# Expert row padding moved from behind each expert's tokens to in front of them, with the step-to-row table, counts and gather offsets reworked

A Trainium2 kernel in raw Bass, reviewed for correctness before it was run.

## The reference

~~~python
import numpy as np
import jax
import jax.numpy as jnp
def _softmax(x, axis=-1):
    return jax.nn.softmax(x, axis=axis)
def _gelu(x):
    return jax.nn.gelu(x, approximate=True)
def _silu(x):
    return jax.nn.silu(x)
def _sigmoid(x):
    return jax.nn.sigmoid(x)
def _layernorm(x, axis=-1, eps=1e-05):
    m = jnp.mean(x, axis=axis, keepdims=True)
    v = jnp.var(x, axis=axis, keepdims=True)
    return (x - m) / jnp.sqrt(v + eps)
def _scatter_add(tgt, idx, src, axis=0):
    return tgt.at[idx].add(src)
def _segment_sum(src, seg, n):
    return jax.ops.segment_sum(src, seg, n)
kernel_name = 'mk_adaln_d1_jaxref_r4_f8030c'
def setup_inputs(seed: int=0):
    np.random.seed(seed)
    _w = jnp.asarray
    def _L0_attn_setup():
        import jax, jax.numpy as jnp
        import numpy as np
        BATCH, SEQ, D_MODEL, D_STATE = (4, 1024, 512, 256)
        key = jax.random.key(seed)
        kx, kb, kc = jax.random.split(key, 3)
        x = jax.random.normal(kx, (BATCH, SEQ, D_MODEL), dtype=jnp.float32)
        B = jax.random.normal(kb, (D_STATE, D_MODEL), dtype=jnp.float32) * 0.01
        C = jax.random.normal(kc, (D_MODEL, D_STATE), dtype=jnp.float32) * 0.01
        D = jnp.zeros((D_MODEL,), dtype=jnp.float32)
        return {'x': x, 'B': B, 'C': C, 'D': D}
    _L0_attn_in = _L0_attn_setup()
    def _L0_ffn_setup():
        import jax, jax.numpy as jnp
        import numpy as np
        E = 8
        K = 2
        DIM = 512
        INTER = 352
        N_SHARED = 2
        STD = 0.02
        key = jax.random.key(seed)
        ks = jax.random.split(key, 9)
        B, S = (2, 512)
        return {'x': jax.random.normal(ks[0], (B, S, DIM), dtype=jnp.float32), 'gate_w': jax.random.normal(ks[1], (E, DIM), dtype=jnp.float32) * STD, 'router_bias': jnp.zeros((E,), dtype=jnp.float32), 'W1': jax.random.normal(ks[2], (E, DIM, INTER), dtype=jnp.float32) * STD, 'W3': jax.random.normal(ks[3], (E, DIM, INTER), dtype=jnp.float32) * STD, 'W2': jax.random.normal(ks[4], (E, INTER, DIM), dtype=jnp.float32) * STD, 'sw1': jax.random.normal(ks[5], (N_SHARED * INTER, DIM), dtype=jnp.float32) * STD, 'sw3': jax.random.normal(ks[6], (N_SHARED * INTER, DIM), dtype=jnp.float32) * STD, 'sw2': jax.random.normal(ks[7], (DIM, N_SHARED * INTER), dtype=jnp.float32) * STD}
    _L0_ffn_in = _L0_ffn_setup()
    _L0_c = _w((lambda *s: np.random.randn(*s).astype(np.float32) * 0.05)(1, 512))
    _L0_wmod = _w((lambda *s: np.random.randn(*s).astype(np.float32) * 0.05)(512, 6 * 512) * 512 ** (-0.5))
    _d = {'L0_attn_x': _L0_attn_in['x'], 'L0_attn_B': _L0_attn_in['B'], 'L0_attn_C': _L0_attn_in['C'], 'L0_attn_D': _L0_attn_in['D'], 'L0_ffn_gate_w': _L0_ffn_in['gate_w'], 'L0_ffn_router_bias': _L0_ffn_in['router_bias'], 'L0_ffn_W1': _L0_ffn_in['W1'], 'L0_ffn_W3': _L0_ffn_in['W3'], 'L0_ffn_W2': _L0_ffn_in['W2'], 'L0_ffn_sw1': _L0_ffn_in['sw1'], 'L0_ffn_sw3': _L0_ffn_in['sw3'], 'L0_ffn_sw2': _L0_ffn_in['sw2'], 'L0_c': _L0_c, 'L0_wmod': _L0_wmod}
    _x0 = _d['L0_attn_x']
    _d['L0_attn_x'] = jax.random.normal(jax.random.fold_in(jax.random.key(seed), 1), (1, 2048, 512), dtype=_x0.dtype)
    del _x0
    return _d
def reference(L0_attn_x, L0_attn_B, L0_attn_C, L0_attn_D, L0_ffn_gate_w, L0_ffn_router_bias, L0_ffn_W1, L0_ffn_W3, L0_ffn_W2, L0_ffn_sw1, L0_ffn_sw3, L0_ffn_sw2, L0_c, L0_wmod):
    def _L0_attn_ref(x, B, C, D):
        import jax, jax.numpy as jnp
        import numpy as np
        BATCH, SEQ, D_MODEL, D_STATE = (4, 1024, 512, 256)
        state = jnp.tanh(jnp.einsum('bsd,nd->bsn', x, B))
        return jnp.einsum('bsn,dn->bsd', state, C) + D * x
    def _L0_ffn_ref(x, gate_w, router_bias, W1, W3, W2, sw1, sw3, sw2):
        import jax, jax.numpy as jnp
        import numpy as np
        E = 8
        K = 2
        DIM = 512
        INTER = 352
        N_SHARED = 2
        STD = 0.02
        B, S, D = x.shape
        X = x.reshape(-1, D)
        T = X.shape[0]
        logits = jnp.einsum('td,ed->te', X, gate_w)
        scores = jax.nn.sigmoid(logits)
        sel = scores + router_bias[None, :]
        _, idx = jax.lax.top_k(sel, K)
        w = jnp.take_along_axis(scores, idx, axis=1)
        w = w / jnp.clip(jnp.sum(w, axis=-1, keepdims=True), 1e-12)
        gate_full = jnp.zeros((T, E), dtype=w.dtype).at[jnp.arange(T)[:, None], idx].set(w)
        h1 = jnp.einsum('td,edh->eth', X, W1)
        h3 = jnp.einsum('td,edh->eth', X, W3)
        y = jnp.einsum('eth,ehd->etd', jax.nn.silu(h1) * h3, W2)
        out = jnp.einsum('etd,te->td', y, gate_full)
        shared = jnp.einsum('th,dh->td', jax.nn.silu(jnp.einsum('td,hd->th', X, sw1)) * jnp.einsum('td,hd->th', X, sw3), sw2)
        out = out + shared
        return out.reshape(B, S, D)
    x = L0_attn_x
    mod = (_silu(L0_c) @ L0_wmod).reshape(L0_c.shape[0], 6, 1, -1)
    sa, ca, ga, sb, cb, gb = (mod[:, 0], mod[:, 1], mod[:, 2], mod[:, 3], mod[:, 4], mod[:, 5])
    ga = (2 * (ga >= 0) - 1) * jnp.maximum(jnp.abs(ga), 0.25)
    gb = (2 * (gb >= 0) - 1) * jnp.maximum(jnp.abs(gb), 0.25)
    h = _layernorm(x, axis=-1) * (1 + ca) + sa
    x = x + ga * _L0_attn_ref(h, L0_attn_B, L0_attn_C, L0_attn_D)
    h = _layernorm(x, axis=-1) * (1 + cb) + sb
    x = x + gb * _L0_ffn_ref(h, L0_ffn_gate_w, L0_ffn_router_bias, L0_ffn_W1, L0_ffn_W3, L0_ffn_W2, L0_ffn_sw1, L0_ffn_sw3, L0_ffn_sw2)
    return x
_drawn_inputs = setup_inputs
def setup_inputs(seed=0):
    import zlib
    import numpy as np
    out = dict(_drawn_inputs(seed))
    spreads = {'L0_attn_D': (0.0, 0.325), 'L0_ffn_router_bias': (0.0, 0.8)}
    factors = {'L0_attn_B': 6.532,
     'L0_attn_C': 6.521,
     'L0_ffn_gate_w': 8.0,
     'L0_ffn_W1': 7.96,
     'L0_ffn_W3': 7.806,
     'L0_ffn_W2': 7.794,
     'L0_ffn_sw1': 3.999,
     'L0_ffn_sw3': 3.911,
     'L0_ffn_sw2': 3.904}
    for name, (base, spread) in spreads.items():
        noise = np.random.default_rng([zlib.crc32(name.encode()), seed]).standard_normal(out[name].shape)
        drawn = base * np.exp(spread * noise) if base else spread * noise
        out[name] = jnp.asarray(drawn.astype(out[name].dtype))
    for name, factor in factors.items():
        out[name] = (out[name] * factor).astype(out[name].dtype)
    return out
~~~

## The kernel before

This version passed the check below.

Parts that the change does not touch are left out, as marked.

~~~python
from contextlib import ExitStack
import concourse.bass as bass
from concourse import mybir
F32 = mybir.dt.float32
F32R = mybir.dt.float32r
BF16 = mybir.dt.bfloat16
I32 = mybir.dt.int32
U32 = mybir.dt.uint32
ALU = mybir.AluOpType
ACT = mybir.ActivationFunctionType
AX = mybir.AxisListType
P = 128
T, D, N, F, E = 2048, 512, 256, 352, 8
KD, KN = D // P, N // P
NT = T // P
NP = NT // 2
KF = -(-F // P)
FP = KF * P
UP = 2 * F
WSZ = KD * UP + KF * D
WDN = KD * UP
PIECES = [(0, WDN // 2), (WDN // 2, WDN), (WDN, WSZ)]
NW = len(PIECES)
SMAX = 2 * T // P + E
SMIN = 2 * T // P
R = T + P
PAD_ACT = 3
KR, KM, KB = 12, 6, 9
SHARED_A, SHARED_B = E + 1, E
EPS = 1e-5
BIG = 3.0e38
_sizes = [("ident", P), ("tri", P), ("ones", P), ("io", 2 * E), ("io8", 2 * E), ("eoff", E),
          ("steps", SMAX), ("thr", NT), ("even", SMAX // 2), ("jseq", E + 2), ("jseq0", E + 2),
          ("par", E + 4)]
COL, _at = {}, 0
for _n, _s in _sizes:
    COL[_n] = (_at, _at + _s)
    _at += _s
CW = _at
TB_ROW, TB_OFF = 0, SMAX
TB_NEED = TB_OFF + SMAX + 1
TB_ORDER = TB_NEED + SMAX + 1
TB_FIN = TB_ORDER + E + 2
TB_N = TB_FIN + E + 2
TB_ITERS = TB_N + E
TB_JEND = TB_ITERS + 1
TB_PAR = TB_ITERS + 2
TBW = TB_PAR + E + 4
def build(nc, x, ccol, wmod, bt, ct, dvec, gwt, rb, w_all, consts, out):
    hs = nc.dram_tensor("hs_rows", (T, D), F32, kind="Internal").ap()
    xs = nc.dram_tensor("xs_rows", (E * R + P, D), F32, kind="Internal").ap()
    ys = nc.dram_tensor("ys_rows", (SMAX * P, D), F32, kind="Internal").ap()
    with ExitStack() as ctx:
        def sb(name, shape, dt=F32):
            return ctx.enter_context(nc.sbuf_tensor(name, shape, dt))
        def sem(name):
            return ctx.enter_context(nc.semaphore(name))
        bank = [ctx.enter_context(nc.psum_tensor(f"bank{i}", [P, 512], F32)) for i in range(8)]
        cst = sb("cst", [P, CW])
        def const(name):
            return cst[:, COL[name][0]:COL[name][1]]
        ident = const("ident")
        tri_b = sb("tri_b", [P, P], BF16)
        ones_b = sb("ones_b", [P, P], BF16)
# ... lines 65 to 108 left out
        mask = sb("mask", [P, 2, E], BF16)
        rbase = sb("rbase", [P, E])
        idx4 = [sb(f"idx4{b}", [P, 4], U32) for b in range(2)]
        sw = sb("sw", [P, 2, NT])
        den = sb("den", [P, NT])
        wts = sb("wts", [P, NT, 2])
        pos = sb("pos", [P, NT, 2])
        nE = sb("nE", [P, E])
        idx = [[sb(f"idx{j}{k}", [P, 1], U32) for k in range(2)] for j in range(2)]
        tr = sb("tr", [1, SMAX])
        ev = sb("ev", [1, SMAX // 2])
        ti = sb("ti", [1, TBW], I32)
        tl = sb("tl", [P, E])
        cum = sb("cum", [P, E])
        base = sb("base", [P, E])
        ne = sb("ne", [1, E])
        rmt = sb("rmt", [1, E])
        ordn = sb("ordn", [1, E])
        tq = sb("tq", [1, SMAX + 1])
        tqi = sb("tqi", [1, SMAX + 1], I32)
        xah, xal = sb("xah", [P, 2, D], F32R), sb("xal", [P, 2, D], F32R)
        xbh = thi[:, :, :].rearrange("p a b -> p (a b)").rearrange("p (b d) -> p b d", b=2)
        xbl = tlo[:, :, :].rearrange("p a b -> p (a b)").rearrange("p (b d) -> p b d", b=2)
        s1 = sb("s1", [P, F])
        gbuf = sb("gbuf", [P, FP])
        gth, gtl = sb("gth", [P, FP], F32R), sb("gtl", [P, FP], F32R)
        big3 = sb("big3", [P, SMAX * E + 8])
        xin = h2
        ybuf = tmpa
        hrow = [mods[:, 0:2, :], tmpa[:, :, :]]
        btr = xtf[:, :, :].rearrange("p b d -> p (b d)").rearrange("p (k n) -> p k n", k=KD)
        cga = h2
        dbc = st[:, :, :].rearrange("p k n -> p (k n)")
# ... lines 142 to 176 left out
        s_xa, s_xb, s_xd = sem("s_xa"), sem("s_xb"), sem("s_xd")
        s_at = sem("s_at")
        s_x1 = sem("s_x1")
        s_u = sem("s_u")
        s_h2 = sem("s_h2")
        s_nat = sem("s_nat")
        s_h2T = sem("s_h2T")
        s_xtf = sem("s_xtf")
        s_gate = sem("s_gate")
        s_sc = sem("s_sc")
        s_rt = sem("s_rt")
        s_hrow = [sem("s_hrow"), sem("s_hrow_last")]
        s_w2g = sem("s_w2g")
        s_scat = sem("s_scat")
        s_rank = sem("s_rank")
        s_cnt, s_row, s_tab = sem("s_cnt"), sem("s_row"), sem("s_tab")
        s_pad, s_pad_act = sem("s_pad"), sem("s_pad_act")
        w_hi, w_raw, w_ready = [sem(f"w_hi{k}") for k in range(NW)], sem("w_raw"), sem("w_ready")
        q = {}
        for sec in "ASC":
            for n in ("xt", "xhi", "xlo", "up", "silu", "g", "gt", "ghi", "glo", "dn", "y", "idx"):
                q[sec, n] = sem(f"{n}_{sec}")
            q[sec, "xin"] = [sem(f"xin{j}_{sec}") for j in range(2)]
            q[sec, "ydma"] = [sem(f"ydma{j}_{sec}") for j in range(2)]
        s_gath = [sem(f"s_gath{j}") for j in range(2)]
        s_c2, s_c3, s_c4 = sem("s_c2"), sem("s_c3"), sem("s_c4")
        block = ctx.enter_context(nc.Block())
        WM = [1, 0, 2, 4, 3, 5]
        def iterations(eng, body, first=0):
            for it in range(first, 5):
                body(it, it, it)
            with eng.Fori(5, NP) as it:
                body(it, 5, NP - 1)
            for it in range(NP, NP + 4):
                body(it, it, it)
        at = [0]
        def value(eng, v):
            if isinstance(v, int):
                return v
            at[0] += 1
            reg = eng.alloc_register(f"value{at[0]}")
            eng.reg_mov(reg, v)
            return reg
        def pairs_of_b(eng):
            return eng.value_load(ti[0:1, TB_ITERS:TB_ITERS + 1], min_val=NP - 2, max_val=SMAX // 2 - 2) + 2
        def is_last(lo):
            return int(lo == NP + 2)
        def live(lag, lo, hi):
            return lo - lag >= 0 and hi - lag < NP
        def pad(eng, first, end, done):
            eng.wait_ge(s_cnt, 1)
            for e in range(first, end):
                n = eng.value_load(ti[0:1, TB_N + e:TB_N + e + 1], min_val=0, max_val=T)
                eng.dma_start(xs[bass.ds(n + e * R, P), :], zrow[:, :]).then_inc(done, 16)
        def steps(eng, iters, step):
            for i in range(2):
                for j in range(2):
                    step(i, j, None, i + j == 0)
            with eng.Fori(2, iters) as i:
                for j in range(2):
                    step(i, j, None, False)
            for c in range(2):
                for j in range(2):
                    step(iters + c, j, c, False)
            with eng.Fori(2, NP - 1) as c:
                for j in range(2):
                    step(iters + c, j, c, False)
            for j in range(2):
                step(iters + (NP - 1), j, NP - 1, j == 1)
        @block.sync
        def _(sp):
# ... lines 248 to 261 left out
            sp.dma_start(btr, bt).then_inc(l_attn, 16)
            sp.dma_start(dbc, dvec.to_broadcast([P, D])).then_inc(l_attn, 16)
            sp.dma_start(cga[:, :, :], ct).then_inc(l_attn, 16)
            for i in range(3, 6):
                piece(i)
            sp.wait_ge(s_mod, 4)
            for k, (a, b) in enumerate(PIECES):
                sp.dma_start(raw[:, a:b], w_all[SHARED_A * P:(SHARED_A + 1) * P, a:b]).then_inc(l_w0[k], 16)
            tiles(1)
            sp.dma_start(gw[:, :, :], gwt).then_inc(l_gate, 16)
            sp.dma_start(rbias[:, :], rb.to_broadcast([P, E])).then_inc(l_gate, 16)
            sp.wait_ge(pchain, 3)
            sp.dma_start(ys[SMIN * P:, :].rearrange("(s p) d -> p s d", p=P),
                         zrow[:, :].unsqueeze(1).to_broadcast([P, SMAX - SMIN, D])).then_inc(s_pad, 16)
            sp.dma_start(xs[E * R:, :], zrow[:, :]).then_inc(s_pad, 16)
            sp.wait_ge(s_mod, 6)
            for g in range(2, 4):
                tiles(g)
            def body(it, lo, hi):
                if live(3, lo, hi):
                    p = it - 3
                    left = value(sp, p * 64)
                    sp.wait_ge(s_nat, p * 16 + 16)
                    if is_last(lo):
                        sp.wait_ge(s_xd, NP)
                    elif lo > 3:
                        sp.wait_ge(s_scat, left)
                    sp.dma_start(hrow[is_last(lo)], hs[bass.ds(p * 2 * P, 2 * P), :].rearrange("(b p) d -> p b d", p=P)
                                 ).then_inc(s_hrow[is_last(lo)], 16)
                if live(2, lo, hi):
                    p = it - 2
                    sp.wait_ge(s_h2, p * 2 + 2)
                    sp.dma_start(hs[bass.ds(p * 2 * P, 2 * P), :].rearrange("(b p) d -> p b d", p=P),
                                 h2[:, :, :]).then_inc(s_nat, 16)
            sp.wait_ge(s_a12, 3)
            sp.wait_ge(s_colT, 1)
            iterations(sp, body)
            def load(src, j, row):
                sp.dma_start(xin[:, j, :], src[bass.ds(row, P), :]).then_inc(q["S", "xin"][j], 16)
            pad(sp, 0, E - PAD_ACT, s_pad)
            sp.wait_ge(s_pad, 16 * (E - PAD_ACT + 2))
            sp.wait_ge(s_pad_act, 16 * PAD_ACT)
            sp.wait_ge(s_scat, 64 * NP)
            sp.wait_ge(s_row, 1)
            def row_of(n):
                return sp.value_load(ti[0:1, bass.ds(n + TB_ROW, 1)], min_val=0, max_val=E * R)
            sp.wait_ge(s_h2T, NP)
            for j in range(2):
                load(xs, j, row_of(j))
            sp.wait_ge(s_tab, 1)
            iters = pairs_of_b(sp)
            def next_b(i, j):
                row = row_of(i * 2 + (j + 3))
                sp.wait_ge(q["S", "xt"], i * 2 + (j + 2))
                load(xs, 1 - j, row)
            def next_c(i, j, tile):
                sp.wait_ge(q["S", "xt"], i * 2 + (j + 2))
                load(hs, 1 - j, tile * P)
            def store_y(i, j):
                sp.wait_ge(q["S", "y"], i * 2 + (j + 1))
                sp.dma_start(ys[bass.ds(i * (2 * P) + j * P, P), :], ybuf[:, j, :]).then_inc(q["S", "ydma"][j], 16)
            def store_out(c, j):
                sp.wait_ge(s_c4, c * 2 + (j + 1))
                sp.dma_start(out[bass.ds(c * (2 * P) + j * P, P), :], ybuf[:, j, :]).then_inc(q["C", "ydma"][j], 16)
            sp.wait_ge(q["S", "xt"], 1)
            load(xs, 0, row_of(2))
            next_b(0, 0)
            next_b(0, 1)
# ... lines 330 to 356 left out
        def _(pool):
            pool.memset(eps_t[:, :], EPS).then_inc(pchain, 1)
            pool.memset(mhalf[:, :], -0.5).then_inc(pchain, 1)
            pool.memset(zrow[:, :], 0.0).then_inc(pchain, 1)
            pool.wait_ge(pchain, 3)
            def fetch(row, off, slot_free):
                pool.dma_start(raw[:, :], w_all[bass.ds(row * P, P), :]).then_inc(w_raw, 16)
                slot_free()
                for k, (a, b) in enumerate(PIECES):
                    pool.dma_start(whi[:, bass.ds(off + a, b - a)], w_all[bass.ds(row * P, P), a:b],
                                   max_dma_last_dim=8192).then_inc(w_hi[k], 16)
            def low(n, off, pieces=range(NW)):
                raw_there, hi_there = value(pool, n * 16), value(pool, n * 16)
                for k in pieces:
# ... lines 371 to 375 left out
                    pool.tensor_tensor(wlo[:, bass.ds(off + a, b - a)], raw[:, a:b],
                                       whi[:, bass.ds(off + a, b - a)].bitcast(F32), ALU.subtract).then_inc(w_ready, 1)
            def with_d(it, lo, hi):
                if live(1, lo, hi):
# ... lines 380 to 391 left out
            def body(it, lo, hi):
# ... lines 393 to 414 left out
                def scatter():
                    p = it - 3
                    landed, known = value(pool, p * 16 + 16), value(pool, p * KR + KR)
                    pool.wait_ge(s_fold, 1)
                    pool.wait_ge(s_hrow[is_last(lo)], 16 if is_last(lo) else landed)
                    pool.wait_ge(s_rt, known)
                    for j in range(2):
                        for k in range(2):
                            pool.indirect_dma_start(
                                xs[:, :], bass.IndirectOffsetOnAxis(ap=idx4[is_last(lo)][:, 2 * j + k:2 * j + k + 1],
                                                              axis=0),
                                hrow[is_last(lo)][:, j, :], None).then_inc(s_scat, 16)
                if live(3, lo, hi) and is_last(lo):
                    scatter()
# ... lines 429 to 451 left out
            def table(at, low_, high_):
                return pool.value_load(ti[0:1, bass.ds(at, 1)], min_val=low_, max_val=high_)
            pool.wait_ge(s_tab, 1)
            for j in range(2):
                pool.wait_ge(q["S", "xin"][j], 16)
# ... lines 457 to 468 left out
            stored = value(pool, iters * 16)
            pool.wait_ge(s_tab, 1)
            for j in range(2):
                pool.wait_ge(q["S", "ydma"][j], stored)
            def gather(i, j, first):
                known, used = value(pool, i * 4 + (2 * j + 2)), None if first else value(pool, i * 2 + (j - 1))
                pool.wait_ge(s_tab, 1)
                pool.wait_ge(q["C", "idx"], known)
                if not first:
# ... lines 478 to 488 left out
        def _(act):
# ... lines 490 to 505 left out
            def body(it, lo, hi):
# ... lines 507 to 518 left out
                if live(3, lo, hi):
# ... lines 520 to 529 left out
                    act.wait_ge(s_gate, p + 1)
                    act.activation(sc[:, bass.ds(p * 2, 2), :],
                                   bank[7][:, 0:2 * E].rearrange("p (b e) -> p b e", b=2),
                                   ACT.Sigmoid).then_inc(s_sc, 1)
# ... lines 534 to 536 left out
                if live(1, lo, hi):
                    p = it - 1
                    act.wait_ge(s_stp, p + 1)
                    if lo > 1:
                        act.wait_ge(s_slo, p)
                    else:
                        act.wait_ge(s_fold, 1)
                        act.wait_ge(s_a12, 1)
                    for n in range(KN):
                        act.activation(st[:, n, :], bank[6][:, n * 2 * P:(n + 1) * 2 * P], ACT.Tanh,
                                       bias=bsa[:, n:n + 1]).then_inc(s_tanh, 1)
                    act.wait_ge(s_tanh, p * 2 + 2)
                    if lo > 1:
                        act.wait_ge(s_at, p)
                    act.activation(shi[:, :, :], st[:, :, :], ACT.Copy).then_inc(s_shi, 1)
                if is_last(lo):
                    pad(act, E - PAD_ACT, E, s_pad_act)
                if live(3, lo, hi):
                    hidden(it - 3, 1, lo)
            act.wait_ge(l_small, 32)
            act.activation(sil[:, :], c_in[:, :], ACT.Silu).then_inc(s_sil, 1)
            def modulation(i):
                m = WM[i]
                act.wait_ge(s_mod, i + 1)
                act.activation(mods[:, m, :], bank[i % 2][:, :], ACT.Identity,
                               bias=const("ones")[:, 0:1] if m in (1, 4) else zrow[:, 0:1]).then_inc(s_modc, 1)
            act.wait_ge(pchain, 3)
            for i in range(4):
                modulation(i)
            body(1, 1, 1)
            modulation(4)
            body(2, 2, 2)
            modulation(5)
            iterations(act, body, 3)
            def high(i, j):
                act.wait_ge(q["S", "xt"], i * 2 + (j + 1))
                act.activation(xbh[:, j, :], bank[j][:, :], ACT.Copy).then_inc(q["S", "xhi"], 1)
            def result(i, j, first):
                act.wait_ge(q["S", "dn"], i * 2 + (j + 1))
                if not first:
                    act.wait_ge(q["S", "ydma"][j], i * 16)
                act.activation(ybuf[:, j, :], bank[5 + j][:, :], ACT.Copy).then_inc(q["S", "y"], 1)
            def step(i, j, c, end):
                first = isinstance(i, int) and end
                if first or not end:
                    if not first:
                        act.wait_ge(q["S", "up"], i * 2 + j)
# ... lines 584 to 594 left out
            act.wait_ge(s_stp, NP)
            act.wait_ge(s_tab, 1)
            iters = pairs_of_b(act)
            high(0, 0)
            steps(act, iters, step)
        @block.tensor
        def _(pe):
# ... lines 602 to 632 left out
            def transposes(dst, src):
                for k in range(KD):
                    mm = pe.transpose(dst[:, k * P:(k + 1) * P], src[:, k * P:(k + 1) * P], ident)
                return mm
            def up(sec, i, j, off, there=None):
                xh, xl = (xah, xal) if sec == "A" else (xbh, xbl)
                pe.wait_ge(q[sec, "xlo"], i * 2 + (j + 1))
# ... lines 640 to 650 left out
                mm.then_inc(q[sec, "up"], 1)
            def down(sec, i, j, off, to, there=None):
                pe.wait_ge(q[sec, "glo"], i * 2 + (j + 1))
                if there:
# ... lines 655 to 784 left out
            def look_up(n, j):
# ... lines 786 to 789 left out
                pe.reg_mov(need_dn[j], need + NW)
            def step(i, j, c, end):
                first, last = isinstance(i, int) and end, not isinstance(i, int) and end
                off = pe.snap(off_b[j], min_val=0, max_val=WSZ)
# ... lines 794 to 814 left out
                turn_g(bank[4]).then_inc(q["S", "gt"], 1)
            pe.wait_ge(s_tab, 1)
            iters = pairs_of_b(pe)
            pe.wait_ge(q["A", "y"], NT)
# ... lines 819 to 827 left out
        def _(dve):
# ... lines 829 to 838 left out
            for k in range(KD):
                dve.tensor_scalar(silb[k], const("ones"), sil[:, k:k + 1], None, ALU.mult).then_inc(s_silb, 1)
            def guard(m, t, done):
                g, t1, t2 = mods[:, m, :], t[:, 0, :], t[:, 1, :]
                link(dve.tensor_scalar(t1, g, 0.0, 2.0, ALU.is_ge, ALU.mult))
                link(dve.scalar_tensor_tensor(t2, g, -1.0, g, ALU.mult, ALU.max))
                link(dve.tensor_scalar(t2, t2, 0.25, None, ALU.max))
                dve.scalar_tensor_tensor(g, t1, -1.0, t2, ALU.add, ALU.mult).then_inc(done, 1)
            first8 = const("io")[:, 0:E]
            which2 = const("io")[:, 0:2].unsqueeze(1).unsqueeze(3).to_broadcast([P, 2, 2, E])
# ... lines 849 to 856 left out
            def low_a(p, j, lo):
                dve.wait_ge(q["A", "ghi"], p * 2 + (j + 1))
                dve.tensor_tensor(gtl[:, :], bank[4 + j][:, 0:FP], gth[:, :].bitcast(F32),
                                  ALU.subtract).then_inc(q["A", "glo"], 1)
            def finish_a(p, j, lo):
                dve.wait_ge(q["A", "dn"], p * 2 + (j + 1))
                xt = x_all[:, bass.ds(p * 2 + j, 1), :].rearrange("p a d -> p (a d)")
                dve.tensor_tensor(xt, bank[j][:, :], xt, ALU.add).then_inc(q["A", "y"], 1)
            def route(it, lo, hi, *which):
# ... lines 866 to 871 left out
                for n in which:
# ... lines 873 to 898 left out
                    if n == 9:
                        ins = dve.tensor_tensor(ra[:, :, :, :], rc[:, :, :].unsqueeze(2).to_broadcast([P, 2, 2, E]),
                                                oh[:, pair, :, :], ALU.mult)
                    if n == 10:
                        ins = dve.tensor_reduce(pos[:, pair, :], ra[:, :, :, :], AX.X, ALU.add)
                    if n == 11:
                        if lo > 3 and not is_last(lo):
                            dve.wait_ge(s_scat, p * 64)
                        rows_of_pair = idx4[is_last(lo)][:, :].rearrange("p (t k) -> p t k", k=2)
                        ins = dve.tensor_scalar(rows_of_pair, pos[:, pair, :], 0.0, None, ALU.add)
                    ins.then_inc(s_rt, 1)
            r0 = slice(0, 1)
            S, J = SMAX, E + 2
            one = const("ones")[r0, 0:E]
            tl0 = tl[r0, :]
            total, last_n = cum[r0, E - 1:E], ordn[:, E - 1:E]
            steps_c = const("steps")[r0, :]
            def over(v, n):
                return v[r0, :].unsqueeze(1).to_broadcast([1, n, E])
            def per(c, n):
                return c.unsqueeze(2).to_broadcast([1, n, E])
            ge = big3[r0, 0:S * E].rearrange("o (s e) -> o s e", e=E)
            state = st[:, :, :].rearrange("p a b -> p (a b)")
            rows = state[r0, 0:S * E].rearrange("o (s e) -> o s e", e=E)
            nums = xtf[r0, 0, 0:S * E].rearrange("o (s e) -> o s e", e=E)
            done, used = (state[r0, S * E + n * J * E:S * E + (n + 1) * J * E].rearrange("o (s e) -> o s e", e=E)
                          for n in range(2))
            def table_rows():
                dve.wait_ge(s_rt, NP * KR)
                link(dve.tensor_tensor(nE[:, :], rbase[:, :], const("eoff"), ALU.subtract))
                b3 = big3[:, 0:E * NT].rearrange("p (e t) -> p e t", e=E)
                link(dve.tensor_tensor(b3, nE[:, :].unsqueeze(2).to_broadcast([P, E, NT]),
                                       const("thr").unsqueeze(1).to_broadcast([P, E, NT]), ALU.is_gt), False)
                dve.tensor_copy(ti[:, TB_N:TB_N + E], nE[r0, :]).then_inc(s_cnt, 1)
                dve.wait_ge(chain, count[0])
                link(dve.tensor_reduce(tl[:, :], b3, AX.X, ALU.add))
                link(dve.tensor_scalar(ne[:, :], tl0, 1.0, None, ALU.min), False)
                link(dve.tensor_tensor_scan(cum[:, :], const("ones")[:, 0:E], tl[:, :], 0.0, ALU.mult, ALU.add), False)
                link(dve.tensor_scalar(rmt[:, :], tl0, -float(P), float(R), ALU.mult, ALU.add))
                link(dve.tensor_copy(ne[:, 0:1], one[:, 0:1]), False)
                link(dve.tensor_tensor(ge, per(steps_c, S), over(cum, S), ALU.is_ge))
                link(dve.tensor_tensor_scan(ordn[:, :], one, ne[:, :], 0.0, ALU.mult, ALU.add), False)
                link(dve.tensor_tensor(rows, ge, over(rmt, S), ALU.mult), False)
                link(dve.tensor_tensor(nums, ge, over(ne, S), ALU.mult))
                link(dve.tensor_reduce(tr[:, :], rows, AX.X, ALU.add), False)
                link(dve.tensor_reduce(tq[:, 0:S], nums, AX.X, ALU.add), False)
                link(dve.tensor_copy(tq[:, S:S + 1], last_n))
                dve.scalar_tensor_tensor(ti[:, TB_ROW:TB_ROW + S], steps_c, float(P), tr[:, :],
                                         ALU.mult, ALU.add).then_inc(s_row, 1)
            def table_rest():
                link(dve.tensor_scalar(tqi[:, :], tq[:, :], 1.0, None, ALU.add), False)
                link(dve.tensor_scalar(ti[:, TB_NEED:TB_NEED + S], tq[:, 0:S], float(NW), float(NW),
                                       ALU.mult, ALU.add), False)
                link(dve.tensor_scalar(ti[:, TB_NEED + S:TB_NEED + S + 1], last_n, float(NW), float(NW),
                                       ALU.mult, ALU.add), False)
                link(dve.tensor_scalar(ev[:, :], const("even")[r0, :], total, None, ALU.is_lt))
                link(dve.tensor_scalar(tqi[:, :], tqi[:, :], 1, None, ALU.bitwise_and), False)
                link(dve.tensor_reduce(tr[:, 0:1], ev[:, :], AX.X, ALU.add), False)
                link(dve.tensor_tensor(done, over(ordn, J), per(const("jseq")[r0, :], J), ALU.is_lt), False)
                link(dve.tensor_tensor(used, over(ordn, J), per(const("jseq0")[r0, :], J), ALU.is_le))
                link(dve.tensor_scalar(ti[:, TB_OFF:TB_OFF + S + 1], tqi[:, :], float(WSZ), None, ALU.mult), False)
                link(dve.tensor_scalar(ti[:, TB_ITERS:TB_ITERS + 1], tr[:, 0:1], -2.0, None, ALU.add), False)
                link(dve.tensor_scalar(ti[:, TB_JEND:TB_JEND + 1], last_n, 2.0, None, ALU.add), False)
                link(dve.tensor_tensor(used, used, over(tl, J), ALU.mult))
                link(dve.tensor_reduce(tr[:, 1:1 + J], done, AX.X, ALU.add), False)
                link(dve.tensor_reduce(tr[:, 1 + J:1 + 2 * J], used, AX.X, ALU.add))
                dve.tensor_copy(ti[:, TB_ORDER:TB_ORDER + J], tr[:, 1:1 + J])
                dve.tensor_scalar(ti[:, TB_FIN:TB_FIN + J], tr[:, 1 + J:1 + 2 * J], 1.0, None,
                                  ALU.max).then_inc(s_tab, 1)
            def first_weights(k):
                a, b = PIECES[k]
                dve.wait_ge(s_w0, k + 1)
                dve.tensor_tensor(wlo[:, a:b], raw[:, a:b], whi[:, a:b].bitcast(F32),
                                  ALU.subtract).then_inc(w_ready, 1)
            def body(it, lo, hi):
                def between(*which):
                    if not is_last(lo):
                        route(it, lo, hi, *which)
                if live(1, lo, hi):
# ... lines 978 to 981 left out
                    for j in range(2):
                        t = slice(j * P, (j + 1) * P)
                        dve.tensor_tensor(tlo[:, :, t], bank[2 + j][:, :].rearrange("p (k m) -> p k m", k=KD),
                                          thi[:, :, t].bitcast(F32), ALU.subtract).then_inc(s_tlo, 1)
                if live(3, lo, hi):
                    p = it - 3
                    for j in range(2):
                        dve.wait_ge(s_xtf, p * 2 + (j + 1))
                        dve.tensor_tensor(xal[:, j, :], bank[4 + j][:, :], xah[:, j, :].bitcast(F32),
                                          ALU.subtract).then_inc(q["A", "xlo"], 1)
                if live(2, lo, hi):
                    p = it - 2
# ... lines 994 to 1004 left out
                if live(2, lo, hi):
                    p = it - 2
                    done = value(dve, p * 2 + 2)
                    dve.wait_ge(l_small, 32)
                    dve.wait_ge(s_x1, done)
                    for j in range(2):
                        xt = x_all[:, bass.ds(p * 2 + j, 1), :].rearrange("p a d -> p (a d)")
                        dve.bn_stats(bn2[:, j, :], xt).then_inc(s_bn2, 1)
                if live(0, lo, hi):
                    done = value(dve, it * 2 + 2)
                    dve.wait_ge(l_small, 32)
                    dve.wait_ge(s_bn1, done)
                    for j in range(2):
                        dve.bn_aggr(mv1[:, j, :], bn1[:, j, :]).then_inc(s_st1, 1)
                if live(2, lo, hi):
                    done = value(dve, (it - 2) * 2 + 2)
                    dve.wait_ge(l_small, 32)
                    dve.wait_ge(s_bn2, done)
                    for j in range(2):
                        dve.bn_aggr(mv2[:, j, :], bn2[:, j, :]).then_inc(s_st2, 1)
# ... lines 1025 to 1030 left out
                if live(2, lo, hi):
# ... lines 1032 to 1036 left out
                    for j in range(2):
                        xt = x_all[:, bass.ds(p * 2 + j, 1), :].rearrange("p a d -> p (a d)")
                        dve.scalar_tensor_tensor(h2[:, j, :], xt, mv2[:, j, 0:1], mods[:, 4, :],
                                                 ALU.subtract, ALU.mult).then_inc(s_u, 1)
                        between(2 + j)
                else:
# ... lines 1043 to 1058 left out
                if live(0, lo, hi):
# ... lines 1060 to 1063 left out
                    for j in range(2):
                        xt = x_all[:, bass.ds(it * 2 + j, 1), :].rearrange("p a d -> p (a d)")
                        dve.tensor_scalar(tbuf[:, j, :], xt, mv1[:, j, 0:1], rs1[:, j:j + 1],
                                          ALU.subtract, ALU.mult).then_inc(s_t, 1)
                if lo == 1:
                    first_weights(0)
                    first_weights(1)
                if live(1, lo, hi):
                    p = it - 1
                    dve.wait_ge(s_shi, p + 1)
                    dve.tensor_tensor(slo[:, :, :], st[:, :, :], shi[:, :, :].bitcast(F32),
                                      ALU.subtract).then_inc(s_slo, 1)
                if is_last(lo):
                    route(it, lo, hi, *range(KM + 1, KR))
                    low_a(it - 3, 0, lo)
                    table_rows()
                if lo == 3:
                    first_weights(2)
                if live(3, lo, hi):
                    product_a(it - 3, 1, lo)
                between(7, 8, 9)
                if live(3, lo, hi):
                    finish_a(it - 3, 0, lo)
                between(10)
                if live(3, lo, hi):
                    low_a(it - 3, 1, lo)
                between(11)
                if is_last(lo):
                    table_rest()
            body(0, 0, 0)
            link(dve.tensor_copy(rbase[:, :], const("eoff")))
            link(dve.tensor_copy(ti[:, TB_PAR:TB_PAR + E + 4], const("par")[0:1, :]))
            dve.wait_ge(s_colT, 1)
            for j in range(2):
                cv = bank[4 + j][:, :].rearrange("p (k m) -> p k m", k=KD)[:, :, 0]
                ins = dve.tensor_copy(cols[:, j, :], cv)
                ins.then_inc(s_cols, 1) if j == 0 else link(ins)
            dve.wait_ge(l_attn, 48)
            for k in range(KD):
                dve.tensor_scalar(bhi[:, k, :], btr[:, k, :], cols[:, 1, k:k + 1], None, ALU.mult).then_inc(s_bhi, 1)
            for k in range(KD):
                dve.wait_ge(s_bhi, k + 1)
                dve.scalar_tensor_tensor(blo[:, k, :], btr[:, k, :], cols[:, 1, k:k + 1],
                                         bhi[:, k, :].bitcast(F32), ALU.mult, ALU.subtract)
            dve.wait_ge(s_modc, 3)
            guard(2, tmpa, s_ga)
# ... lines 1110 to 1113 left out
            link(dve.tensor_copy(chi[:, :, :], cga[:, :, :]))
            dve.tensor_tensor(clo[:, :, :], cga[:, :, :], chi[:, :, :].bitcast(F32), ALU.subtract).then_inc(s_foldc, 1)
            body(1, 1, 1)
            dve.wait_ge(s_foldc, 1)
# ... lines 1118 to 1123 left out
            link(dve.memset(gbuf[:, F:FP], 0.0))
            body(3, 3, 3)
            for g in range(2, 4):
                dve.wait_ge(l_x[g], 16)
            body(4, 4, 4)
            with dve.Fori(5, NP) as it:
                body(it, 5, NP - 1)
            for it in range(NP, NP + 4):
                body(it, it, it)
            def routed():
                ty = state[:, 0:NT * E].rearrange("p (t e) -> p t e", e=E)
                yp = state[:, NT * E:NT * E + NT]
                link(dve.tensor_tensor(base[:, :], cum[:, :], tl[:, :], ALU.subtract))
                link(dve.scalar_tensor_tensor(base[:, :], base[:, :], float(P), const("eoff"),
                                              ALU.mult, ALU.subtract))
                for k in range(2):
                    link(dve.tensor_tensor(ty, oh[:, :, k, :], sc[:, :, :], ALU.mult))
                    link(dve.tensor_reduce(sw[:, k, :], ty, AX.X, ALU.add))
                    link(dve.tensor_tensor(ty, oh[:, :, k, :], base[:, :].unsqueeze(1).to_broadcast([P, NT, E]),
                                           ALU.mult))
                    link(dve.tensor_reduce(yp, ty, AX.X, ALU.add))
                    link(dve.tensor_tensor(pos[:, :, k], pos[:, :, k], yp, ALU.add))
                link(dve.tensor_tensor(den[:, :], sw[:, 0, :], sw[:, 1, :], ALU.add))
                link(dve.tensor_scalar(den[:, :], den[:, :], 1e-12, None, ALU.max))
                link(dve.reciprocal(den[:, :], den[:, :]))
                for k in range(2):
                    link(dve.tensor_tensor(wts[:, :, k], sw[:, k, :], den[:, :], ALU.mult))
            def lows(i, j):
                dve.wait_ge(q["S", "xhi"], i * 2 + (j + 1))
                dve.tensor_tensor(xbl[:, j, :], bank[j][:, :], xbh[:, j, :].bitcast(F32),
                                  ALU.subtract).then_inc(q["S", "xlo"], 1)
            def offsets(c, j, first):
                if not first:
                    dve.wait_ge(s_gath[j], c * 32)
                for k in range(2):
                    dve.tensor_copy(idx[j][k][:, :], pos[:, bass.ds(c * 2 + j, 1), k]).then_inc(q["C", "idx"], 1)
            def finish(i, c, j):
                dve.wait_ge(q["S", "dn"], i * 2 + (j + 1))
                xt = x_all[:, bass.ds(c * 2 + j, 1), :].rearrange("p a d -> p (a d)")
                y, n = ybuf[:, j, :], c * 2 + (j + 1)
                dve.wait_ge(s_gath[j], c * 32 + 32)
# ... lines 1165 to 1176 left out
                dve.tensor_tensor(y, y, xt, ALU.add).then_inc(s_c4, 1)
            def step(i, j, c, end):
                first, last = isinstance(i, int) and end, not isinstance(i, int) and end
                if not last:
# ... lines 1181 to 1191 left out
                dve.tensor_tensor(gtl[:, :], bank[4][:, 0:FP], gth[:, :].bitcast(F32),
                                  ALU.subtract).then_inc(q["S", "glo"], 1)
                if c is not None and not (isinstance(c, int) and c + j == 0):
                    finish(i - 1 + j, c - 1 + j, 1 - j)
                    if not last:
                        offsets(c + j, 1 - j, False)
            dve.wait_ge(s_stp, NP)
            dve.wait_ge(s_tab, 1)
            iters = pairs_of_b(dve)
            lows(0, 0)
# ... lines 1202 to 1207 left out
def kernel(L0_attn_x, L0_attn_B, L0_attn_C, L0_attn_D, L0_ffn_gate_w, L0_ffn_router_bias, L0_ffn_W1,
# ... lines 1209 to 1233 left out
    put("io", np.tile(np.arange(E), 2))
    put("io8", np.tile(np.arange(E) + E, 2))
# ... lines 1236 to 1256 left out
    args = [nc.dram_tensor(k, a.shape, mybir.dt.from_np(a.dtype), kind="ExternalInput").ap()
            for k, a in arrays.items()]
    res = nc.dram_tensor("out", (T, D), F32, kind="ExternalOutput").ap()
# ... lines 1260 to 1263 left out
~~~

## The change

The routed rows of each expert used to be followed by a block of zero rows, which could only be written once the token counts were known, late in the kernel and by register-addressed DMAs on two queues. This version puts the zero block at the fixed front of every expert's region, so a single early DMA writes all of them. Tokens are scattered from row `e*R + P` onwards, and each expert's tiles are aligned to end at its last token through a per-expert `lead` offset. The row table and the gather base take `lead` into account, and the `s_cnt` and `s_pad_act` handshakes and the `TB_N` table entries go away.

~~~diff
--- before.py
+++ after.py
@@ -23,9 +23,8 @@
 NW = len(PIECES)
 SMAX = 2 * T // P + E
 SMIN = 2 * T // P
 R = T + P
-PAD_ACT = 3
 KR, KM, KB = 12, 6, 9
 SHARED_A, SHARED_B = E + 1, E
 EPS = 1e-5
 BIG = 3.0e38
@@ -40,10 +39,9 @@
 TB_ROW, TB_OFF = 0, SMAX
 TB_NEED = TB_OFF + SMAX + 1
 TB_ORDER = TB_NEED + SMAX + 1
 TB_FIN = TB_ORDER + E + 2
-TB_N = TB_FIN + E + 2
-TB_ITERS = TB_N + E
+TB_ITERS = TB_FIN + E + 2
 TB_JEND = TB_ITERS + 1
 TB_PAR = TB_ITERS + 2
 TBW = TB_PAR + E + 4
 def build(nc, x, ccol, wmod, bt, ct, dvec, gwt, rb, w_all, consts, out):
@@ -122,8 +120,9 @@
         cum = sb("cum", [P, E])
         base = sb("base", [P, E])
         ne = sb("ne", [1, E])
         rmt = sb("rmt", [1, E])
+        lead = sb("lead", [P, E + 1])
         ordn = sb("ordn", [1, E])
         tq = sb("tq", [1, SMAX + 1])
         tqi = sb("tqi", [1, SMAX + 1], I32)
         xah, xal = sb("xah", [P, 2, D], F32R), sb("xal", [P, 2, D], F32R)
@@ -188,10 +187,10 @@
         s_hrow = [sem("s_hrow"), sem("s_hrow_last")]
         s_w2g = sem("s_w2g")
         s_scat = sem("s_scat")
         s_rank = sem("s_rank")
-        s_cnt, s_row, s_tab = sem("s_cnt"), sem("s_row"), sem("s_tab")
-        s_pad, s_pad_act = sem("s_pad"), sem("s_pad_act")
+        s_row, s_tab = sem("s_row"), sem("s_tab")
+        s_pad = sem("s_pad")
         w_hi, w_raw, w_ready = [sem(f"w_hi{k}") for k in range(NW)], sem("w_raw"), sem("w_ready")
         q = {}
         for sec in "ASC":
             for n in ("xt", "xhi", "xlo", "up", "silu", "g", "gt", "ghi", "glo", "dn", "y", "idx"):
@@ -222,13 +221,8 @@
         def is_last(lo):
             return int(lo == NP + 2)
         def live(lag, lo, hi):
             return lo - lag >= 0 and hi - lag < NP
-        def pad(eng, first, end, done):
-            eng.wait_ge(s_cnt, 1)
-            for e in range(first, end):
-                n = eng.value_load(ti[0:1, TB_N + e:TB_N + e + 1], min_val=0, max_val=T)
-                eng.dma_start(xs[bass.ds(n + e * R, P), :], zrow[:, :]).then_inc(done, 16)
         def steps(eng, iters, step):
             for i in range(2):
                 for j in range(2):
                     step(i, j, None, i + j == 0)
@@ -273,8 +267,10 @@
             sp.wait_ge(pchain, 3)
             sp.dma_start(ys[SMIN * P:, :].rearrange("(s p) d -> p s d", p=P),
                          zrow[:, :].unsqueeze(1).to_broadcast([P, SMAX - SMIN, D])).then_inc(s_pad, 16)
             sp.dma_start(xs[E * R:, :], zrow[:, :]).then_inc(s_pad, 16)
+            sp.dma_start(xs[0:E * R, :].rearrange("(e r) d -> r e d", r=R)[0:P],
+                         zrow[:, :].unsqueeze(1).to_broadcast([P, E, D])).then_inc(s_pad, 16)
             sp.wait_ge(s_mod, 6)
             for g in range(2, 4):
                 tiles(g)
             def body(it, lo, hi):
@@ -297,11 +293,9 @@
             sp.wait_ge(s_colT, 1)
             iterations(sp, body)
             def load(src, j, row):
                 sp.dma_start(xin[:, j, :], src[bass.ds(row, P), :]).then_inc(q["S", "xin"][j], 16)
-            pad(sp, 0, E - PAD_ACT, s_pad)
-            sp.wait_ge(s_pad, 16 * (E - PAD_ACT + 2))
-            sp.wait_ge(s_pad_act, 16 * PAD_ACT)
+            sp.wait_ge(s_pad, 48)
             sp.wait_ge(s_scat, 64 * NP)
             sp.wait_ge(s_row, 1)
             def row_of(n):
                 return sp.value_load(ti[0:1, bass.ds(n + TB_ROW, 1)], min_val=0, max_val=E * R)
@@ -548,10 +542,8 @@
                     act.wait_ge(s_tanh, p * 2 + 2)
                     if lo > 1:
                         act.wait_ge(s_at, p)
                     act.activation(shi[:, :, :], st[:, :, :], ACT.Copy).then_inc(s_shi, 1)
-                if is_last(lo):
-                    pad(act, E - PAD_ACT, E, s_pad_act)
                 if live(3, lo, hi):
                     hidden(it - 3, 1, lo)
             act.wait_ge(l_small, 32)
             act.activation(sil[:, :], c_in[:, :], ACT.Silu).then_inc(s_sil, 1)
@@ -924,26 +916,29 @@
             done, used = (state[r0, S * E + n * J * E:S * E + (n + 1) * J * E].rearrange("o (s e) -> o s e", e=E)
                           for n in range(2))
             def table_rows():
                 dve.wait_ge(s_rt, NP * KR)
-                link(dve.tensor_tensor(nE[:, :], rbase[:, :], const("eoff"), ALU.subtract))
+                link(dve.scalar_tensor_tensor(nE[:, :], rbase[:, :], -float(P), const("eoff"), ALU.add, ALU.subtract))
                 b3 = big3[:, 0:E * NT].rearrange("p (e t) -> p e t", e=E)
                 link(dve.tensor_tensor(b3, nE[:, :].unsqueeze(2).to_broadcast([P, E, NT]),
                                        const("thr").unsqueeze(1).to_broadcast([P, E, NT]), ALU.is_gt), False)
-                dve.tensor_copy(ti[:, TB_N:TB_N + E], nE[r0, :]).then_inc(s_cnt, 1)
                 dve.wait_ge(chain, count[0])
                 link(dve.tensor_reduce(tl[:, :], b3, AX.X, ALU.add))
                 link(dve.tensor_scalar(ne[:, :], tl0, 1.0, None, ALU.min), False)
                 link(dve.tensor_tensor_scan(cum[:, :], const("ones")[:, 0:E], tl[:, :], 0.0, ALU.mult, ALU.add), False)
-                link(dve.tensor_scalar(rmt[:, :], tl0, -float(P), float(R), ALU.mult, ALU.add))
-                link(dve.tensor_copy(ne[:, 0:1], one[:, 0:1]), False)
+                link(dve.tensor_scalar(lead[:, 0:E], tl[:, :], -float(P), float(P), ALU.mult, ALU.add), False)
+                link(dve.tensor_scalar(rmt[:, :], nE[r0, :], -1.0, float(R), ALU.mult, ALU.add))
+                link(dve.tensor_tensor(lead[:, 0:E], lead[:, 0:E], nE[:, :], ALU.add), False)
+                link(dve.tensor_copy(ne[:, 0:1], one[:, 0:1]))
+                link(dve.tensor_tensor(rmt[:, :], rmt[:, :], lead[r0, 1:E + 1], ALU.add), False)
                 link(dve.tensor_tensor(ge, per(steps_c, S), over(cum, S), ALU.is_ge))
                 link(dve.tensor_tensor_scan(ordn[:, :], one, ne[:, :], 0.0, ALU.mult, ALU.add), False)
                 link(dve.tensor_tensor(rows, ge, over(rmt, S), ALU.mult), False)
                 link(dve.tensor_tensor(nums, ge, over(ne, S), ALU.mult))
                 link(dve.tensor_reduce(tr[:, :], rows, AX.X, ALU.add), False)
                 link(dve.tensor_reduce(tq[:, 0:S], nums, AX.X, ALU.add), False)
                 link(dve.tensor_copy(tq[:, S:S + 1], last_n))
+                link(dve.tensor_scalar(tr[:, :], tr[:, :], lead[r0, 0:1], None, ALU.add))
                 dve.scalar_tensor_tensor(ti[:, TB_ROW:TB_ROW + S], steps_c, float(P), tr[:, :],
                                          ALU.mult, ALU.add).then_inc(s_row, 1)
             def table_rest():
                 link(dve.tensor_scalar(tqi[:, :], tq[:, :], 1.0, None, ALU.add), False)
@@ -1090,9 +1085,10 @@
                 between(11)
                 if is_last(lo):
                     table_rest()
             body(0, 0, 0)
-            link(dve.tensor_copy(rbase[:, :], const("eoff")))
+            link(dve.tensor_scalar(rbase[:, :], const("eoff"), float(P), None, ALU.add), False)
+            link(dve.memset(lead[:, E:E + 1], 0.0))
             link(dve.tensor_copy(ti[:, TB_PAR:TB_PAR + E + 4], const("par")[0:1, :]))
             dve.wait_ge(s_colT, 1)
             for j in range(2):
                 cv = bank[4 + j][:, :].rearrange("p (k m) -> p k m", k=KD)[:, :, 0]
@@ -1135,8 +1131,9 @@
                 yp = state[:, NT * E:NT * E + NT]
                 link(dve.tensor_tensor(base[:, :], cum[:, :], tl[:, :], ALU.subtract))
                 link(dve.scalar_tensor_tensor(base[:, :], base[:, :], float(P), const("eoff"),
                                               ALU.mult, ALU.subtract))
+                link(dve.tensor_tensor(base[:, :], base[:, :], lead[:, 0:E], ALU.subtract))
                 for k in range(2):
                     link(dve.tensor_tensor(ty, oh[:, :, k, :], sc[:, :, :], ALU.mult))
                     link(dve.tensor_reduce(sw[:, k, :], ty, AX.X, ALU.add))
                     link(dve.tensor_tensor(ty, oh[:, :, k, :], base[:, :].unsqueeze(1).to_broadcast([P, NT, E]),
~~~

## The check

The check is the build for the chip, then a run in the instruction-level simulator with its race detector on. The run must end, and the outputs must be finite and agree with the reference within bounds. The ways it can end:

A. it passes
B. a data race: two accesses to the same memory (SBUF, PSUM or DRAM) that nothing orders, a PSUM bank conflict among them
C. a semaphore race: a wait that different increments can meet, or an increment or clear that is not ordered with a wait and can change what the wait sees
D. deadlock or hang: instructions wait on each other for ever, whether the build finds the cycle, the simulator stops, or the run times out
E. NaN or inf turns up in an output or on the way
F. wrong values: finite, but they differ from the reference by more than the check allows
G. a read of memory that was never written or still holds another tile's data, or an access out of bounds
H. the build refuses the kernel: no space, an operand or instruction that the hardware rules do not allow, or a check of the builder such as low-precision accumulation
I. the chip stops the program with an error

## The review, before the run

**Layout.** `R = T + P` is unchanged. The new pad DMA, `xs[0:E * R, :].rearrange("(e r) d -> r e d", r=R)[0:P]`, zeroes rows e·R to e·R+127. `rbase` starts at `eoff + P`, so tokens occupy e·R+128 to e·R+127+n. The largest row is E·R−1, which is in bounds.

**Pad ordering.** SP issues three DMAs on `s_pad`, giving 48, and `sp.wait_ge(s_pad, 48)` precedes every load from `xs`. `s_scat` is still awaited at 64·NP. Pads and scatters touch disjoint rows, as in the version that passed. Every visible use of `s_cnt`, `s_pad_act` and `TB_N` is gone, with no visible wait left orphaned.

**DVE chain.** `nE` is completed before `b3`, and `tl` before its readers. `lead = P − P·tl` is finished by the wait after the first `rmt` write. `lead += nE` is finished by the wait after the `ne[:, 0:1]` copy. The second `rmt` write is finished by the wait after `ge`. `lead[:, E]` is memset at the start. No same-engine read-after-write hazard shows up.

**Meaning of `lead`.** lead = P − P·tl + n. For n=1 it is 1 and for n=128 it is 128. The tiles span e·R+lead to e·R+P+n−1, ending on the last token. `routed` subtracts `lead` from `base`, so a token maps to cumprev·P + P + rank − lead. This agrees with that layout.

**Row table: the least trusted place.** Step s of expert e must read e·R + (s − cumprev)·P + lead[e]. The code computes s·P + lead[0] + Σ_{k<e} rmt[k]. The increment must therefore be R − P·tl[k] − lead[k] + lead[k+1]. Substituting lead[k], the P·tl terms cancel and leave R − P − n[k] + lead[k+1], which is T − n[k] + lead[k+1].

The code has `dve.tensor_scalar(rmt[:, :], nE[r0, :], -1.0, float(R), ALU.mult, ALU.add)` followed by adding `lead[r0, 1:E + 1]`, so it gives R − n[k] + lead[k+1]. The constant P inside `lead` is not taken off, and each preceding expert adds 128 extra rows.

Take n0 = n1 = 1, so tl = 1 and lead = 1 for both. Step 1 should read from R+1, where the token at R+128 is the last row of the tile. The table gives 128 + 1 + (R − 1 + 1) = R+129. The tile covers R+129 to R+256 and misses the token entirely.

In general expert e reads e·128 rows too late. Expert 0 is right. For any later expert, the last e tiles (all of them if it has fewer) lie wholly past its tokens. Neither the pad DMA nor the scatter writes those rows, unless the expert is so full that the window reaches the next region's pad. With 4096 assignments over eight experts, some later expert has such rows. `xs` is an internal DRAM tensor, so they hold the simulator's NaN. They pass through `xin`, the PE transposes and the FFN into `ys`, and the gathers bring them into `out`.

**Past the end.** For s = total the table should give E·R, the zero block. It gives E·R + 8·128, beyond `max_val=E * R` and beyond the tensor's E·R+P rows. An odd total uses that step as its padding step, so an out-of-bounds complaint is possible. NaN rows should be met at earlier steps.

**Ruled out.** No visible wait lost its producer, so a hang is unlikely. Operand shapes match: `rmt` and `lead[r0, 1:E+1]` are both [1, E]. All row numbers are exact in fp32.

If the unwritten DRAM were finite, the same defect would appear as wrong values.

A 3%, B 3%, C 1%, D 1%, E 52%, F 14%, G 24%, H 1%, I 1%.

Forecast: E

## The result

The version produced NaN or inf.

~~~text
NonfiniteError: xs_rows has 65536 nan elements, 100%
~~~

## The repair

A later version passed the same check. Against the failing version:

~~~diff
--- before.py
+++ after.py
@@ -920,19 +920,19 @@
                 link(dve.scalar_tensor_tensor(nE[:, :], rbase[:, :], -float(P), const("eoff"), ALU.add, ALU.subtract))
                 b3 = big3[:, 0:E * NT].rearrange("p (e t) -> p e t", e=E)
                 link(dve.tensor_tensor(b3, nE[:, :].unsqueeze(2).to_broadcast([P, E, NT]),
                                        const("thr").unsqueeze(1).to_broadcast([P, E, NT]), ALU.is_gt), False)
                 dve.wait_ge(chain, count[0])
                 link(dve.tensor_reduce(tl[:, :], b3, AX.X, ALU.add))
                 link(dve.tensor_scalar(ne[:, :], tl0, 1.0, None, ALU.min), False)
                 link(dve.tensor_tensor_scan(cum[:, :], const("ones")[:, 0:E], tl[:, :], 0.0, ALU.mult, ALU.add), False)
                 link(dve.tensor_scalar(lead[:, 0:E], tl[:, :], -float(P), float(P), ALU.mult, ALU.add), False)
-                link(dve.tensor_scalar(rmt[:, :], nE[r0, :], -1.0, float(R), ALU.mult, ALU.add))
+                link(dve.tensor_scalar(rmt[:, :], nE[r0, :], -1.0, float(R - P), ALU.mult, ALU.add))
                 link(dve.tensor_tensor(lead[:, 0:E], lead[:, 0:E], nE[:, :], ALU.add), False)
                 link(dve.tensor_copy(ne[:, 0:1], one[:, 0:1]))
                 link(dve.tensor_tensor(rmt[:, :], rmt[:, :], lead[r0, 1:E + 1], ALU.add), False)
                 link(dve.tensor_tensor(ge, per(steps_c, S), over(cum, S), ALU.is_ge))
                 link(dve.tensor_tensor_scan(ordn[:, :], one, ne[:, :], 0.0, ALU.mult, ALU.add), False)
                 link(dve.tensor_tensor(rows, ge, over(rmt, S), ALU.mult), False)
                 link(dve.tensor_tensor(nums, ge, over(ne, S), ALU.mult))
                 link(dve.tensor_reduce(tr[:, :], rows, AX.X, ALU.add), False)
                 link(dve.tensor_reduce(tq[:, 0:S], nums, AX.X, ALU.add), False)
~~~

## Why

**The fault** is the constant in `dve.tensor_scalar(rmt[:, :], nE[r0, :], -1.0, float(R), ALU.mult, ALU.add)`. It should be `float(R - P)`, because `lead` already carries one P.

**What the table has to hold.** Tokens of expert e now sit from row e·R + P. Its tiles end on the last token, so they begin at e·R + lead[e], with lead = P − P·tl + n. The row table is built as s·P + lead[0] + the sum of `rmt[k]` over experts already finished. For the sum to move from expert k's tiles to expert k+1's, `rmt[k]` must be R − P·tl[k] − lead[k] + lead[k+1]. Substituting lead[k] gives R − P − n[k] + lead[k+1].

**What it holds.** The changed lines produce R − n[k] + lead[k+1]. Each finished expert therefore adds 128 rows too many, and expert e starts e·128 rows late. With one token in each of experts 0 and 1, step 1 should read from row R+1. It reads from R+129, one row past the token at R+128.

**How the message arises.** The shift is a whole number of tiles, so for expert e ≥ 1 the last e tiles (or all, if fewer) begin at or after the row behind its last token. In the code shown, three things write `xs`:

- the front pad DMA, rows e·R to e·R+127;
- the block at `xs[E * R:, :]`;
- the scatters.

None of them writes the rows behind the tokens, unless an expert is so full that the window reaches the next region's pad. They still hold the simulator's NaN. `load(xs, ...)` reads 128 rows of 512 elements, which is 65536. The message reports 65536 NaN and 100%, the signature of one load lying wholly in unwritten rows. A load that covered some written rows would have shown a smaller share.

**Why the old kernel did not meet this.** There `rmt` was R − P·tl, with no `lead` term, and the zero rows followed the tokens.

**The repair** changes one constant, `float(R)` to `float(R - P)`. Then `rmt[k]` equals R − P·tl[k] − lead[k] + lead[k+1] exactly, and the sum telescopes. Expert e's first step gives e·R + lead[e]. At s = total, with `lead[:, E]` set to 0, the table gives E·R, the zero block. This is a cure: each expert's loads cover its scattered rows and the pad rows just in front of them. The repair adds no mask and no zero fill. No other line differs.

**Not involved.** The early pad DMA, `sp.wait_ge(s_pad, 48)`, the new `rbase`, the removal of `s_cnt` and `s_pad_act`, and the `lead` subtraction in `routed` are all unchanged in the later version that passed.

**Not settled.** The message does not name the step or the expert, and the token counts are not shown. The failing table also gives E·R + 1024 at s = total, past `max_val=E * R`. Whether an out-of-bounds complaint would have followed is not run.

## On a chip

Yes. The row numbers come from the kernel's own arithmetic, so a chip would also load the wrong rows for every expert after the first that has tokens. The matching `ys` rows would be computed from other tokens, from pad zeros or from whatever that DRAM held, and the gathers would add them into `out`. This rests on the code and was not run on a chip.

## The review in hindsight

The review named the faulty line, the missing P and the outcome. The step that decided it was writing down the row each step must read, deriving the required increment of `rmt`, and comparing it with the code: "The constant P inside `lead` is not taken off, and each preceding expert adds 128 extra rows." The example with n0 = n1 = 1 (R+129 instead of R+1) confirmed it by hand.

It then asked who writes the rows behind the tokens, found nobody, and so chose NaN over plain wrong values. Its remark that the last e tiles lie wholly past the tokens fits the 100% in the message.

One detail differs. It described the NaN travelling through `xin`, the transposes and the FFN into `out`, while the check stopped at `xs_rows`, the source of the load. The code alone did not tell whether the tool would report such a read as NaN or as unwritten memory, and the split between E and G reflected that.

## What to carry to other kernels

When a change moves padding or alignment inside a region, write the address each table entry must give and derive the per-step increment from it. Check that a running sum of increments telescopes, with any constant hidden in a new term accounted for. Work at least the second group and the entry past the last one, since the first group has no accumulated error. Then ask whether the rows a wrong offset would reach were ever written: here that made an addressing slip appear as NaN.
